# A change to a kernel

A Trainium2 kernel in raw Bass. Each change is traced through the code before it is run; then its result is given, and at the end why.

## The inputs

From the reference program:

~~~python
kernel_name = 'mk_adaln_d1_jaxref_r4_0abbfa'
_drawn_inputs = setup_inputs
def setup_inputs(seed: int=0):
    np.random.seed(seed)
    _w = jnp.asarray
    def _L0_attn_setup():
        import math
        import jax, jax.numpy as jnp
        import numpy as np
        EMB = 256
        HEADS = 16
        HEAD_DIM = EMB // HEADS
        def _srms_norm(x, eps=1e-12):
            dtype = x.dtype
            xf = x.astype(jnp.float32)
            scale = 1.0 / math.sqrt(x.shape[-1])
            n = jnp.linalg.norm(xf * scale, axis=-1, keepdims=True)
            return (xf / jnp.maximum(n, eps)).astype(dtype)
        key = jax.random.key(seed)
        ks = jax.random.split(key, 6)
        b, l = (4, 1024)
        x = jax.random.normal(ks[0], (b, l, EMB), dtype=jnp.float32)
        std = math.sqrt(2.0 / (EMB + EMB))
        Wq = jax.random.normal(ks[1], (EMB, EMB), dtype=jnp.float32) * std
        Wk = jax.random.normal(ks[2], (EMB, EMB), dtype=jnp.float32) * std
        Wv = jax.random.normal(ks[3], (EMB, EMB), dtype=jnp.float32) * std
        Wu = jax.random.normal(ks[4], (EMB, EMB), dtype=jnp.float32) * std
        Wo = jax.random.normal(ks[5], (EMB, EMB), dtype=jnp.float32) * std
        return {'x': x, 'Wq': Wq, 'Wk': Wk, 'Wv': Wv, 'Wu': Wu, 'Wo': Wo}
    _L0_attn_in = _L0_attn_setup()
    def _L0_ffn_setup():
        import jax, jax.numpy as jnp
        import numpy as np
        key = jax.random.key(seed)
        k1, k2, k3, k4 = jax.random.split(key, 4)
        B, T, M = (4, 512, 256)
        E, F = (16, 1024)
        x = jax.random.normal(k1, (B, T, M), dtype=jnp.float32) * 0.02
        Wg = jax.random.normal(k2, (M, E), dtype=jnp.float32) * 0.02
        w1 = jax.random.normal(k3, (E, M, F), dtype=jnp.float32) * 0.02
        w2 = jax.random.normal(k4, (E, F, M), dtype=jnp.float32) * 0.02
        return {'x': x, 'Wg': Wg, 'w1': w1, 'w2': w2}
    _L0_ffn_in = _L0_ffn_setup()
    _L0_c = _w((lambda *s: np.random.randn(*s).astype(np.float32) * 0.05)(4, 256))
    _L0_wmod = _w((lambda *s: np.random.randn(*s).astype(np.float32) * 0.05)(256, 6 * 256) * 256 ** (-0.5))
    _d = {'L0_attn_x': _L0_attn_in['x'], 'L0_attn_Wq': _L0_attn_in['Wq'], 'L0_attn_Wk': _L0_attn_in['Wk'], 'L0_attn_Wv': _L0_attn_in['Wv'], 'L0_attn_Wu': _L0_attn_in['Wu'], 'L0_attn_Wo': _L0_attn_in['Wo'], 'L0_ffn_Wg': _L0_ffn_in['Wg'], 'L0_ffn_w1': _L0_ffn_in['w1'], 'L0_ffn_w2': _L0_ffn_in['w2'], 'L0_c': _L0_c, 'L0_wmod': _L0_wmod}
    _x0 = _d['L0_attn_x']
    _d['L0_attn_x'] = jax.random.normal(jax.random.fold_in(jax.random.key(seed), 1), (4, 2048, 256), dtype=_x0.dtype)
    del _x0
    return _d
def setup_inputs(seed=0):
    import zlib
    import numpy as np
    out = dict(_drawn_inputs(seed))
    spreads = {}
    factors = {'L0_ffn_Wg': 8.0, 'L0_ffn_w1': 8.0, 'L0_ffn_w2': 8.0}
    for name, (base, spread) in spreads.items():
        noise = np.random.default_rng([zlib.crc32(name.encode()), seed]).standard_normal(out[name].shape)
        drawn = base * np.exp(spread * noise) if base else spread * noise
        out[name] = jnp.asarray(drawn.astype(out[name].dtype))
    for name, factor in factors.items():
        out[name] = (out[name] * factor).astype(out[name].dtype)
    return out
~~~

## The kernel

This version passes the check below. Parts that the changes do not touch are left out, as marked.

~~~python
from contextlib import ExitStack
import concourse.bass as bass
from concourse import mybir
ALU = mybir.AluOpType
ACT = mybir.ActivationFunctionType
AX = mybir.AxisListType
F32 = mybir.dt.float32
F32R = mybir.dt.float32r
BF16 = mybir.dt.bfloat16
U32 = mybir.dt.uint32
P = 128
START = 2
def n(count):
    return count + START
def adaln_block_kernel(nc, x, w_kvuq, w_o, w_gate, w_experts, c_t, w_mod, out):
    NBLK, _, XW = x.shape
    D = w_o.shape[2]
    H = D // P
    T = XW // D
    BLK = T * P
    NB = c_t.shape[2]
    PER = NBLK // NB
    E = w_gate.shape[2]
    EW = w_experts.shape[2]
    F = EW // (2 * H)
    NF = F // P
# ... lines 27 to 29 left out
    ROW = 2 * D + 8
    GATE0, TOKEN = 2 * D, 2 * D + NB
    FAR = 65536.0
    LN_EPS, RMS_FLOOR = 1e-5, 1e-12
# ... lines 34 to 39 stand in the diff
            return ctx.enter_context(nc.semaphore(name))
        bank = [ctx.enter_context(nc.psum_tensor(f"bank{i}", [P, 512], F32)) for i in range(8)]
        X = bank[0:2]
# ... lines 43 to 54 stand in the diff
        def asb(name, shape, dt=F32):
            return sb(name, shape, dt, attention)
        before = asb("before", [P, P], BF16)
# ... lines 58 to 72 left out
        c_silu = asb("c_silu", [P, H, NB])
        shift1 = asb("shift1", [P, H, NBLK])
        scale1 = asb("scale1", [P, H, NBLK])
        GA, SB, CB = range(3)
        mods = asb("mods", [P, NB, 3, D])
# ... lines 78 to 96 left out
        kv_lo = asb("kv_lo", [P, H, P], F32R)
# ... lines 98 to 109 stand in the diff
        x1 = asb("x1", [P, T, D])
# ... lines 111 to 131 left out
        picked = asb("picked", [P, T, E])
        place = asb("place", [P, T])
        over = asb("over", [P, T])
        first_slot = asb("first_slot", [P, T])
# ... lines 136 to 148 stand in the diff
        weights_in = sem("weights_in")
        x_in, xr_in = sem("x_in"), sem("xr_in")
# ... lines 151 to 165 stand in the diff
            sem(s) for s in ("att_done", "g_turned", "wo_done", "h2_turned", "logits_done", "places_done"))
        e_turned, hid_done, y_part = sem("e_turned"), sem("hid_done"), sem("y_part")
        xn_done, h_scaled, kv_hi_out, u_out, q_out, sq_out, rms_out = (
            sem(s) for s in ("xn_done", "h_scaled", "kv_hi_out", "u_out", "q_out", "sq_out", "rms_out"))
        gt_hi_out, x1_copied, h2t_out, prob_out = (
            sem(s) for s in ("gt_hi_out", "x1_copied", "h2t_out", "prob_out"))
        e_hi_out, f_hi_out, w_hi_out, factor0_out = (
            sem(s) for s in ("e_hi_out", "f_hi_out", "w_hi_out", "factor0_out"))
# ... lines 174 to 183 left out
        e_lo_done, f_lo_done, w_lo_done, factor_step, scaled_done, token_done = (
            sem(s) for s in ("e_lo_done", "f_lo_done", "w_lo_done", "factor_step", "scaled_done", "token_done"))
        stats1_seen, stats2_seen, scatter_turn = (
            sem(s) for s in ("stats1_seen", "stats2_seen", "scatter_turn"))
        rstd1_step, rstd1_done, h_lo_done, q_lo_done, rstd2_done, res_done = (
            sem(s) for s in ("rstd1_step", "rstd1_done", "h_lo_done", "q_lo_done", "rstd2_done", "res_done"))
        block = ctx.enter_context(nc.Block())
        def run_steps(eng, step, batch_end, last):
# ... lines 192 to 211 left out
        def run_experts(eng, body, last):
            body(0, 0, 0, False, True)
            body(1, 0, 1, True, True)
            with eng.Fori(1, E // 2 - 1) as pair:
                body(2 * pair, pair, 0, True, True)
                body(2 * pair + 1, pair, 1, True, True)
# ... lines 218 to 223 stand in the diff
        @block.sync
# ... lines 225 to 231 stand in the diff
                for e in range(PER):
                    sp.dma_start(slots[s * PER + e], rows[:, :, :]).then_inc(zeros_out, 16)
            def load_x(i):
                sp.wait_ge(xn_done, n(i))
                sp.dma_start(xa[:, :, :], x[i]).then_inc(x_in, 16)
            def swap_x1(j, more):
                sp.wait_ge(x1_done, n(2 * j + 2))
# ... lines 239 to 273 stand in the diff
            start_counts(pool, rstd1_step, rstd1_done, h_lo_done, q_lo_done, rstd2_done, res_done)
# ... lines 275 to 277 left out
            nc.gpsimd.memset(ident[:, :], 0.0).then_inc(tri_made, 1)
# ... lines 279 to 315 left out
            def step(i, b, r, p1, p2, p3, ahead):
# ... lines 317 to 332 left out
            def batch_end(b):
                if isinstance(b, int) and b == 0:
                    split_q(0, 0)
# ... lines 336 to 338 left out
            def scatter_rows(k):
# ... lines 340 to 344 left out
                for t in range(T):
                    nc.gpsimd.indirect_dma_start(
                        dispatched, bass.IndirectOffsetOnAxis(ap=slot_no[:, t:t + 1], axis=0),
                        rows[:, t, :], None, bounds_check=E * CAP - 1, oob_is_err=False).then_inc(rows_out, 16)
            def last(k):
                rstd_second(k)
                scatter_rows(k)
# ... lines 352 to 359 stand in the diff
                pool.wait_ge(x1_out, 16 * NBLK)
# ... lines 361 to 366 left out
            def body(e, pair, y, prev, nxt):
# ... lines 368 to 371 left out
        def _(act):
# ... lines 373 to 380 left out
            def normalise_first(i):
                act.wait_ge(rstd1_done, n(i + 1))
                act.wait_ge(h_turned, n(2 * i))
                for t in range(T):
                    ins = nc.scalar.activation(xn[:, t, :], xa[:, t, :], ACT.Identity, bias=bias1[:, t:t + 1],
                                               scale=rstd1[:, t:t + 1])
                ins.then_inc(xn_done, 1)
# ... lines 388 to 402 left out
            def kv_high(i, t):
                act.wait_ge(kv_done, n(4 * i + t + 1))
                act.wait_ge(kv_summed, n(4 * i + t - 1))
                nc.scalar.activation(k_hi[t % 2][:, :], KV[t % 2][:, 0:D], ACT.Relu)
                nc.scalar.activation(v2[t % 2][:, :, 0:P], KV[t % 2][:, D:2 * D].rearrange("p (c w) -> p c w", c=H),
                                     ACT.Copy).then_inc(kv_hi_out, 1)
# ... lines 409 to 412 left out
            def copy_x1(k):
                act.wait_ge(x1_done, n(2 * k + 2))
                act.wait_ge(rows_out, 16 * (T * k + 1))
                act.wait_ge(zeros_out, 16 * E)
                nc.scalar.activation(rows[:, :, D:2 * D], x1[:, :, :], ACT.Copy).then_inc(x1_copied, 1)
# ... lines 418 to 426 left out
            normalise_first(0)
            scale_h(0)
            def step(i, b, r, p1, p2, p3, ahead):
# ... lines 430 to 436 stand in the diff
                        act.wait_ge(ssq_sum, n(j))
# ... lines 438 to 458 stand in the diff
                    keep_q(i, j, r, 0, p2)
                if p2:
                    for c in range(H):
# ... lines 462 to 467 stand in the diff
                    silu_u(i, r, 1)
                    keep_q(i, j, r, 1, p2)
                if ahead:
# ... lines 471 to 478 left out
            def batch_end(b):
                if isinstance(b, int) and b == 0:
                    q_high(0, 0)
            def last(k):
                copy_x1(k)
# ... lines 484 to 523 stand in the diff
            start_counts(dve, stats1_done, mv1_done, var1_done, kv_lo_done, places_read,
# ... lines 525 to 531 stand in the diff
            def norm_stats_first(i):
                dve.wait_ge(x_in, 16 * (i + 1))
                for t in range(T):
                    ins = nc.vector.bn_stats(stats1[:, t, :], xa[:, t, :])
                ins.then_inc(stats1_done, 1)
                dve.wait_ge(stats1_done, n(i + 1))
                dve.sem_inc(stats1_seen, 1)
                for t in range(T):
                    ins = nc.vector.bn_aggr(mv1[:, t, :], stats1[:, t, :])
                ins.then_inc(mv1_done, 1)
                dve.wait_ge(mv1_done, n(i + 1))
# ... lines 543 to 551 stand in the diff
                                        w4_hi[:, c, :], ALU.subtract).then_inc(w4_lo_done, 1)
            dve.wait_ge(mod_t_done, 1)
            by_row = UB[:, 0:2 * H * NB].rearrange("p (a c b) -> p a c b", a=2, c=H)
            nc.vector.tensor_copy(shift1[:, :, :].rearrange("p c (b r) -> p c b r", r=PER),
                                  by_row[:, 0, :, :].unsqueeze(3).to_broadcast([P, H, NB, PER])).then_inc(mod_t_read, 1)
# ... lines 557 to 559 left out
            def kv_low(i, t):
                dve.wait_ge(kv_hi_out, n(4 * i + t + 1))
                nc.vector.scalar_tensor_tensor(out=k_lo[t % 2][:, :], in0=KV[t % 2][:, 0:D], scalar=0.0,
                                               in1=k_hi[t % 2][:, :], op0=ALU.max, op1=ALU.subtract)
                nc.vector.tensor_tensor(v2[t % 2][:, :, P:2 * P],
                                        KV[t % 2][:, D:2 * D].rearrange("p (c w) -> p c w", c=H),
                                        v2[t % 2][:, :, 0:P], ALU.subtract).then_inc(kv_lo_done, 1)
            def batch_end(b):
# ... lines 568 to 575 left out
                nc.vector.tensor_tensor(kv_a[:, :, :], kv_a[:, :, :], kv_b[:, :, :], ALU.add).then_inc(att_kv_step, 1)
                dve.wait_ge(att_kv_step, n(3 * b + 2))
                nc.vector.tensor_copy(kv_hi[:, :, :], kv_a[:, :, :]).then_inc(att_kv_step, 1)
                dve.wait_ge(att_kv_step, n(3 * b + 3))
# ... lines 580 to 586 stand in the diff
                nc.vector.tensor_copy(wog_hi[:, :, :], wog).then_inc(wog_step, 1)
                dve.wait_ge(wog_step, n(2 * b + 2))
# ... lines 589 to 615 stand in the diff
                    ins = nc.vector.bn_stats(stats2[:, t, :], x1[:, t, :])
# ... lines 617 to 689 left out
            def step(i, b, r, p1, p2, p3, ahead):
                j, k = i - PER, i - PER - 1
                if p3:
                    stats_second(k)
                if p1:
# ... lines 695 to 704 stand in the diff
                        dve.wait_ge(g_turned, n(2 * j))
                        dve.wait_ge(u_out, n(2 * j + pr + 1))
                        dve.wait_ge(sq_out, n(2 * j + pr + 1))
                        nc.vector.tensor_tensor(g[:, 2 * pr:2 * pr + 2, :].rearrange("p t d -> p (t d)"), O[pr][:, :],
                                                u_ring[:, r, 2 * pr:2 * pr + 2, :].rearrange("p t d -> p (t d)"),
                                                ALU.mult).then_inc(gated, 1)
                    nc.vector.tensor_reduce(ssq[:, :], sq[:, :, :].rearrange("p t (h w) -> p (t h) w", w=HEAD),
                                            AX.X, ALU.add).then_inc(ssq_sum, 1)
                    dve.wait_ge(ssq_sum, n(j + 1))
# ... lines 714 to 719 stand in the diff
                if p2:
# ... lines 721 to 737 left out
                if p2:
                    for pr in range(2):
# ... lines 740 to 745 left out
# ... lines 746 to 755 stand in the diff
                modulate(k)
# ... lines 757 to 773 stand in the diff
            def scale_y(e, y):
                dve.wait_ge(y_part, n(NF * (e + 1)))
                dve.wait_ge(factor_step, n((NB - 1) * (e + 1)))
                results_landed(e)
                for pr in range(2):
                    ins = nc.vector.tensor_tensor(res[y][:, 2 * pr:2 * pr + 2, :].rearrange("p t d -> p (t d)"),
                                                  Y[y][pr][:, :],
                                                  factor[:, 2 * pr:2 * pr + 2, :].rearrange("p t d -> p (t d)"), ALU.mult)
# ... lines 782 to 820 stand in the diff
                for c in range(H):
                    for t in range(T):
# ... lines 823 to 829 stand in the diff
                    for kk in range(H):
# ... lines 831 to 836 stand in the diff
# ... lines 837 to 842 left out
            def project_tile(i, t):
# ... lines 844 to 889 left out
            def attend(j, bj):
                pe.wait_ge(att_kv, n(bj + 1))
                pe.wait_ge(q_lo_done, n(2 * j + 2))
                for pr in range(2):
                    pe.wait_ge(x1_done, n(2 * j - 1 + pr))
                    for t in (2 * pr, 2 * pr + 1):
                        for c in range(H):
                            dst = O[pr][:, (t % 2) * D + c * P:(t % 2) * D + (c + 1) * P]
                            nc.tensor.matmul(dst, q_hi[:, c, tile(t)], kv_hi[:, c, :], start=True, stop=False)
                            nc.tensor.matmul(dst, q_hi[:, c, tile(t)], kv_lo[:, c, :], start=False, stop=False)
                            ins = nc.tensor.matmul(dst, q_lo[:, c, tile(t)], kv_hi[:, c, :], start=False, stop=True)
                    ins.then_inc(att_done, 1)
# ... lines 902 to 930 left out
            def count_places(k):
# ... lines 932 to 943 left out
                ins.then_inc(places_done, 1)
            def step(i, b, r, p1, p2, p3, ahead):
# ... lines 946 to 958 stand in the diff
                    turn_h2(k, i if p1 else None)
                if p1:
# ... lines 961 to 973 left out
                if ahead:
                    turn_xn(i + 1, j if p2 else None)
                if p3:
# ... lines 977 to 1044 stand in the diff
    import concourse.bacc as bacc
    from concourse.bass_utils import run_bass_kernel_spmd
    def halves(w):
# ... lines 1048 to 1053 left out
    w1 = np.asarray(L0_ffn_w1).reshape(experts, -1, P, hidden).transpose(0, 2, 1, 3).reshape(experts, P, -1)
    w2 = np.asarray(L0_ffn_w2).reshape(experts, -1, P, d).transpose(0, 2, 1, 3).reshape(experts, P, -1)
# ... lines 1056 to 1071 left out
~~~

## The check

Each version is built for the chip and then run in the instruction-level simulator with its race detector on. The run must end, and the outputs must be finite and agree with the reference within bounds. A version can fail by a data race, a semaphore race, a deadlock, NaN or inf, wrong values, a read of memory that it has not written, or a refusal by the build. The simulator fills memory that was never written with NaN and refuses most reads of bytes that still belong to an earlier tile.

## Change 1, to the kernel above

~~~diff
--- before.py
+++ after.py
@@ -34,6 +34,9 @@
     assert CAP == BLK and H == 2 and T == 4 and PER == 4 and D % HEAD == 0
     dispatched = nc.dram_tensor("dispatched_dram", [E * CAP, ROW], F32, kind="Internal").ap()
     slots = dispatched.rearrange("(e p t) w -> e p (t w)", p=P, t=T)
+    mod_dram = nc.dram_tensor("mod_rows_dram", [NB, 4, D], F32, kind="Internal").ap()
+    slots_rows = dispatched.rearrange("(e p t) w -> e p t w", p=P, t=T)
+    slots_h, slots_x1 = slots_rows[:, :, :, 0:D], slots_rows[:, :, :, D:ROW]
     out_blocks = out.rearrange("(i p t) d -> i p (t d)", p=P, t=T)
     with ExitStack() as ctx:
         def sem(name):
@@ -43,12 +46,13 @@
         KV = bank[2:4]
         UB, KVSUM = bank[4], bank[5]
         O = bank[6:8]
+        HID = KV + X[0:1]
         Y = [[UB, KVSUM], O]
         def sb(name, shape, dt=F32, stack=ctx):
             return stack.enter_context(nc.sbuf_tensor(name, shape, dt))
         ident = sb("ident", [P, P])
         gb_all = sb("gb_all", [P, NB, D])
-        w_raw = sb("w_raw", [P, EW])
+        w_raw = [sb("w_raw0", [P, EW]), None]
         w_hi = [sb("w_hi0", [P, EW], F32R), None]
         w_lo = [sb("w_lo0", [P, EW], F32R), None]
         attention = ExitStack()
@@ -98,12 +102,12 @@
         q_hi = asb("q_hi", [P, H, BLK], F32R)
         q_lo = asb("q_lo", [P, H, BLK], F32R)
         sq = asb("sq", [P, T, D])
-        c_wide = sq[:, :, :].rearrange("p t d -> p (t d)").rearrange("p (h b w) -> p h b w", h=H, b=NB)
         ssq = asb("ssq", [P, T * NH])
         rms = asb("rms", [P, T * NH])
         rrms = asb("rrms", [P, T * NH])
         g = asb("g", [P, T, D])
-        g_size, g_sign = g[:, 0, :], g[:, 1, :]
+        mod_rows = g[0:NB, :, :]
+        g_size, g_sign = sq[0:NB, 0, :], sq[0:NB, 1, :]
         gt_hi = asb("gt_hi", [P, H, BLK], F32R)
         gt_lo = asb("gt_lo", [P, H, BLK], F32R)
         xr = asb("xr", [P, T, D])
@@ -136,13 +140,16 @@
         slot = asb("slot", [P, T])
         slot_no = asb("slot_no", [P, T], U32)
         attention.close()
+        w_raw[1] = sb("w_raw1", [P, EW])
         w_hi[1] = sb("w_hi1", [P, EW], F32R)
         w_lo[1] = sb("w_lo1", [P, EW], F32R)
-        got = [sb(f"got{i}", [P, T, ROW]) for i in range(2)]
+        got_h = [sb(f"got_h{i}", [P, T, D]) for i in range(2)]
+        got_x1 = [sb(f"got_x1{i}", [P, T, ROW - D]) for i in range(2)]
+        GATE1, TOKEN1 = GATE0 - D, TOKEN - D
         e_hi = [sb(f"e_hi{i}", [P, H, BLK], F32R) for i in range(2)]
         e_lo = [sb(f"e_lo{i}", [P, H, BLK], F32R) for i in range(2)]
-        f_hi = [sb(f"f_hi{i}", [P, BLK], F32R) for i in range(2)]
-        f_lo = [sb(f"f_lo{i}", [P, BLK], F32R) for i in range(2)]
+        f_hi = [sb(f"f_hi{i}", [P, BLK], F32R) for i in range(3)]
+        f_lo = [sb(f"f_lo{i}", [P, BLK], F32R) for i in range(3)]
         factor = sb("factor", [P, T, D])
         res = [sb(f"res{i}", [P, T, D]) for i in range(2)]
         token_at = [sb(f"token_at{i}", [P, T], U32) for i in range(2)]
@@ -151,15 +158,16 @@
         zeros_out = sem("zeros_out")
         x1_out = sem("x1_out")
         rows_out = sem("rows_out")
-        w_in = sem("w_in")
-        got_in = [sem("got_in0"), sem("got_in1")]
+        w_in = [sem("w_in0"), sem("w_in1")]
+        h_in = [sem("h_in0"), sem("h_in1")]
+        x1_in = [sem("x1_in0"), sem("x1_in1")]
         res_out = sem("res_out")
         rows_zero, consts_pool, consts_dve = sem("rows_zero"), sem("consts_pool"), sem("consts_dve")
         tri_made = sem("tri_made")
         c_ready, mod_t_done, mod_t_read, w4_hi_done, w4_lo_done = (
             sem(s) for s in ("c_ready", "mod_t_done", "mod_t_read", "w4_hi_done", "w4_lo_done"))
-        c_spread, mod_done, mod_read, g_guard = (
-            sem(s) for s in ("c_spread", "mod_done", "mod_read", "g_guard"))
+        mod_done, g_guard, mod_rows_out, mods_in = (
+            sem(s) for s in ("mod_done", "g_guard", "mod_rows_out", "mods_in"))
         h_turned, kv_done, u_done, q_done, kv_summed = (
             sem(s) for s in ("h_turned", "kv_done", "u_done", "q_done", "kv_summed"))
         att_done, g_turned, wo_done, h2_turned, logits_done, places_done = (
@@ -218,6 +226,8 @@
             body(E - 2, E // 2 - 1, 0, True, True)
             body(E - 1, E // 2 - 1, 1, True, False)
             last(E - 1, E // 2 - 1, 1)
+        def chunk_freed(e, f):
+            return NF * e + (f - 2 if f >= 3 else (-1, 0, 0)[f])
         def start_counts(eng, *sems):
             for s in sems:
                 eng.sem_inc(s, START)
@@ -225,7 +235,7 @@
         def _(sp):
             sp.dma_start(xa[:, :, :], x[0]).then_inc(x_in, 16)
             sp.dma_start(q_ring[:, 0:2, :, :], w_kvuq).then_inc(weights_in, 16)
-            sp.dma_start(w_raw[:, 0:H * 6 * D], w_mod).then_inc(weights_in, 16)
+            sp.dma_start(w_raw[0][:, 0:H * 6 * D], w_mod).then_inc(weights_in, 16)
             sp.dma_start(wo[:, :, :], w_o).then_inc(weights_in, 16)
             sp.wait_ge(rows_zero, 1)
             def zero_slots(s):
@@ -239,35 +249,57 @@
                 sp.dma_start(out_blocks[j], x1[:, :, :]).then_inc(x1_out, 16)
                 if more:
                     sp.dma_start(xr[:, :, :], x[j + 1]).then_inc(xr_in, 16)
+            load_x(1)
+            sp.wait_ge(g_guard, 6)
+            sp.dma_start(mod_dram, mod_rows).then_inc(mod_rows_out, 16)
+            sp.wait_ge(mod_rows_out, 16)
+            sp.dma_start(mods[:, :, :, :], mod_dram[:, 0:3, :].unsqueeze(0).to_broadcast([P, NB, 3, D])).then_inc(mods_in, 16)
+            sp.dma_start(gb_all[:, :, :], mod_dram[:, 3, :].unsqueeze(0).to_broadcast([P, NB, D])).then_inc(mods_in, 16)
             with sp.Fori(0, PER) as s:
-                load_x(s + 1)
+                load_x(s + 2)
                 zero_slots(s)
             sp.dma_start(xr[:, :, :], x[0]).then_inc(xr_in, 16)
-            with sp.Fori(PER, NBLK - 1) as s:
-                load_x(s + 1)
+            sp.wait_ge(mod_done, 2)
+            sp.dma_start(w_raw[0][:, :], w_experts[0]).then_inc(w_in[0], 16)
+            with sp.Fori(PER, NBLK - 2) as s:
+                load_x(s + 2)
                 swap_x1(s - PER, True)
-            sp.wait_ge(mod_done, n(2 * NB))
-            sp.dma_start(w_raw[:, :], w_experts[0]).then_inc(w_in, 16)
-            with sp.Fori(NBLK - 1 - PER, NBLK - 1) as j:
+            with sp.Fori(NBLK - 2 - PER, NBLK - 1) as j:
                 swap_x1(j, True)
             swap_x1(NBLK - 1, False)
             sp.wait_ge(x1_out, 16 * NBLK)
             sp.wait_ge(rows_out, 16 * (NBLK * T + 1))
-            sp.dma_start(got[0][:, :, :], slots[0]).then_inc(got_in[0], 16)
-            sp.dma_start(got[1][:, :, :], slots[1]).then_inc(got_in[1], 16)
-            def load_w(e):
-                sp.wait_ge(w_hi_out, n(4 * e))
-                sp.wait_ge(w_lo_done, n(4 * e))
-                sp.dma_start(w_raw[:, :], w_experts[e]).then_inc(w_in, 16)
-            def load_rows(e, y):
-                sp.wait_ge(res_done, n(e - 1))
-                sp.dma_start(got[y][:, :, :], slots[e]).then_inc(got_in[y], 16)
-            load_w(1)
-            with sp.Fori(1, E // 2) as pair:
-                load_w(2 * pair)
-                load_rows(2 * pair, 0)
-                load_w(2 * pair + 1)
-                load_rows(2 * pair + 1, 1)
+            def load_h(e, y):
+                if not (isinstance(e, int) and e < 2):
+                    sp.wait_ge(e_turned, n(2 * (e - 1)))
+                sp.dma_start(got_h[y][:, :, :], slots_h[e]).then_inc(h_in[y], 16)
+            def load_x1(e, y):
+                if not (isinstance(e, int) and e < 2):
+                    sp.wait_ge(res_done, n(e - 1))
+                sp.dma_start(got_x1[y][:, :, :], slots_x1[e]).then_inc(x1_in[y], 16)
+            def load_w(e, y):
+                if not (isinstance(e, int) and e < 2):
+                    sp.wait_ge(w_hi_out, n(4 * (e - 1)))
+                    sp.wait_ge(w_lo_done, n(4 * (e - 1)))
+                sp.dma_start(w_raw[y][:, :], w_experts[e]).then_inc(w_in[y], 16)
+            load_h(0, 0)
+            load_w(1, 1)
+            load_h(1, 1)
+            load_x1(0, 0)
+            load_x1(1, 1)
+            load_h(2, 0)
+            load_w(2, 0)
+            with sp.Fori(1, E // 2 - 1) as pair:
+                load_x1(2 * pair, 0)
+                load_h(2 * pair + 1, 1)
+                load_w(2 * pair + 1, 1)
+                load_x1(2 * pair + 1, 1)
+                load_h(2 * pair + 2, 0)
+                load_w(2 * pair + 2, 0)
+            load_x1(E - 2, 0)
+            load_h(E - 1, 1)
+            load_w(E - 1, 1)
+            load_x1(E - 1, 1)
             sp.wait_ge(res_out, 16 * (E * T + 1))
         @block.gpsimd
         def _(pool):
@@ -352,8 +384,8 @@
             run_steps(pool, step, batch_end, last)
             def finish(e, pair, y):
                 pool.wait_ge(scaled_done, n(e + 1))
-                pool.wait_ge(got_in[y], 16 * (pair + 1))
-                nc.gpsimd.tensor_tensor(res[y][:, :, :], res[y][:, :, :], got[y][:, :, D:2 * D],
+                pool.wait_ge(x1_in[y], 16 * (pair + 1))
+                nc.gpsimd.tensor_tensor(res[y][:, :, :], res[y][:, :, :], got_x1[y][:, :, 0:D],
                                         ALU.add).then_inc(res_done, 1)
                 pool.wait_ge(token_done, n(e + 1))
                 pool.wait_ge(res_done, n(e + 1))
@@ -430,7 +462,6 @@
                 j, k = i - PER, i - PER - 1
                 if p1:
                     kv_high(i, 0)
-                    kv_high(i, 1)
                 if p2:
                     for pr in range(2):
                         act.wait_ge(att_done, n(2 * j + pr + 1))
@@ -438,21 +469,21 @@
                         nc.scalar.activation(sq[:, 2 * pr:2 * pr + 2, :].rearrange("p t d -> p (t d)"),
                                              O[pr][:, :], ACT.Square).then_inc(sq_out, 1)
                 if p1:
+                    kv_high(i, 1)
                     if p2:
                         act.wait_ge(gated, n(2 * j + 2))
                     silu_u(i, r, 0)
-                    kv_high(i, 2)
-                if p3:
-                    copy_x1(k)
                 if p2:
                     act.wait_ge(ssq_done, n(j + 1))
                     nc.scalar.activation(rms[:, :], ssq[:, :], ACT.Sqrt, scale=1.0 / HEAD).then_inc(rms_out, 1)
                 if p1:
+                    kv_high(i, 2)
+                if p3:
+                    copy_x1(k)
+                if p1:
                     kv_high(i, 3)
                 if p2 and has_next(j):
                     q_high(j + 1, (r + 1) % PER)
-                if ahead:
-                    normalise_first(i + 1)
                 if p3:
                     keep_h2t(k)
                 if p1:
@@ -462,6 +493,8 @@
                         act.wait_ge(g_turned, n(2 * j + c + 1))
                         act.wait_ge(wo_done, n(2 * j))
                         nc.scalar.activation(gt_hi[:, c, :], X[c][:, :], ACT.Copy).then_inc(gt_hi_out, 1)
+                if ahead:
+                    normalise_first(i + 1)
                 if p3:
                     exp_logits(k)
                 if p1:
@@ -484,40 +517,40 @@
                 keep_h2t(k)
                 exp_logits(k)
             run_steps(act, step, batch_end, last)
-            def split_w(e, y, piece):
-                act.wait_ge(w_in, 16 * (e + 1))
-                act.wait_ge(y_part, n(NF * (e - 1)))
+            def split_w(e, pair, y, piece):
+                act.wait_ge(w_in[y], 16 * (pair + 1))
+                act.wait_ge(hid_done if piece < 2 else y_part, n(NF * (e - 1)))
                 part = slice(piece * EW // 4, (piece + 1) * EW // 4)
-                nc.scalar.activation(w_hi[y][:, part], w_raw[:, part], ACT.Copy).then_inc(w_hi_out, 1)
-            def rows_high(e, y):
-                for c in range(H):
-                    act.wait_ge(e_turned, n(2 * e + c + 1))
-                    act.wait_ge(hid_done, n(NF * (e - 1)))
-                    nc.scalar.activation(e_hi[y][:, c, :], X[c][:, :], ACT.Copy).then_inc(e_hi_out, 1)
-            act.wait_ge(w_in, 16)
+                nc.scalar.activation(w_hi[y][:, part], w_raw[y][:, part], ACT.Copy).then_inc(w_hi_out, 1)
+            def rows_high(e, y, c):
+                act.wait_ge(e_turned, n(2 * e + c + 1))
+                act.wait_ge(hid_done, n(NF * (e - 1)))
+                nc.scalar.activation(e_hi[y][:, c, :], X[1][:, :], ACT.Copy).then_inc(e_hi_out, 1)
+            act.wait_ge(mods_in, 32)
+            act.wait_ge(w_in[0], 16)
             for piece in range(4):
                 part = slice(piece * EW // 4, (piece + 1) * EW // 4)
-                nc.scalar.activation(w_hi[0][:, part], w_raw[:, part], ACT.Copy).then_inc(w_hi_out, 1)
-            act.wait_ge(e_turned, n(1))
-            nc.scalar.activation(e_hi[0][:, 0, :], X[0][:, :], ACT.Copy).then_inc(e_hi_out, 1)
-            act.wait_ge(e_turned, n(2))
-            nc.scalar.activation(e_hi[0][:, 1, :], X[1][:, :], ACT.Copy).then_inc(e_hi_out, 1)
+                nc.scalar.activation(w_hi[0][:, part], w_raw[0][:, part], ACT.Copy).then_inc(w_hi_out, 1)
+            for c in range(H):
+                act.wait_ge(e_turned, n(c + 1))
+                nc.scalar.activation(e_hi[0][:, c, :], X[1][:, :], ACT.Copy).then_inc(e_hi_out, 1)
             def body(e, pair, y, prev, nxt):
+                next_pair = pair + 1 if y else pair
                 for f in range(NF):
                     act.wait_ge(hid_done, n(NF * e + f + 1))
-                    act.wait_ge(y_part, n(NF * e + f - 1))
-                    nc.scalar.activation(f_hi[f % 2][:, :], KV[f % 2][:, :], ACT.Relu).then_inc(f_hi_out, 1)
-                    if nxt and f % 2 == 1:
-                        split_w(e + 1, 1 - y, f // 2)
-                    if f == 2:
+                    act.wait_ge(y_part, n(chunk_freed(e, f)))
+                    nc.scalar.activation(f_hi[f % 3][:, :], HID[f % 3][:, :], ACT.Relu).then_inc(f_hi_out, 1)
+                    if nxt and f < 4:
+                        split_w(e + 1, next_pair, 1 - y, f)
+                    if f == 3:
                         act.wait_ge(scaled_done, n(e))
-                        act.wait_ge(got_in[y], 16 * (pair + 1))
+                        act.wait_ge(x1_in[y], 16 * (pair + 1))
                         for t in range(T):
                             ins = nc.scalar.activation(factor[:, t, :], gb_all[:, 0, :], ACT.Copy,
-                                                       scale=got[y][:, t, GATE0:GATE0 + 1])
+                                                       scale=got_x1[y][:, t, GATE1:GATE1 + 1])
                         ins.then_inc(factor0_out, 1)
-                    if nxt and f == NF - 1:
-                        rows_high(e + 1, 1 - y)
+                    if nxt and f in (5, 7):
+                        rows_high(e + 1, 1 - y, (f - 5) // 2)
             run_experts(act, body, lambda e, pair, y: None)
         @block.vector
         def _(dve):
@@ -525,7 +558,7 @@
                          att_kv, att_kv_step, wog_step, wog_done, gated, ssq_sum, ssq_done, rrms_done, g_done,
                          gt_lo_done, x1_done, stats2_done, mv2_done, var2_done, xc_done, h2_done,
                          route_step, shifted_done, chosen_done, slot_step, slots_done,
-                         e_lo_done, f_lo_done, w_lo_done, factor_step, scaled_done, token_done, mod_read)
+                         e_lo_done, f_lo_done, w_lo_done, factor_step, scaled_done, token_done)
             nc.vector.memset(exponent[:, :], -0.5).then_inc(consts_dve, 1)
             nc.vector.memset(ones[:, :], 1.0).then_inc(consts_dve, 1)
             nc.vector.memset(seen[:, :], 0.0).then_inc(consts_dve, 1)
@@ -543,9 +576,6 @@
                 nc.vector.tensor_scalar(neg_mean1[:, :], mv1[:, :, 0], -1.0, None, ALU.mult)
                 nc.vector.tensor_scalar(var1[:, :], mv1[:, :, 1], LN_EPS, None, ALU.add).then_inc(var1_done, 1)
             norm_stats_first(0)
-            dve.wait_ge(c_ready, 1)
-            nc.vector.tensor_copy(c_wide,
-                                  c_silu[:, :, :].unsqueeze(3).to_broadcast([P, H, NB, P])).then_inc(c_spread, 1)
             for c in range(H):
                 dve.wait_ge(w4_hi_done, c + 1)
                 nc.vector.tensor_tensor(w4_lo[:, c, :], q_ring[:, c, :, :].rearrange("p h w -> p (h w)"),
@@ -580,7 +610,7 @@
                 nc.vector.tensor_tensor(kv_lo[:, :, :], kv_a[:, :, :], kv_hi[:, :, :],
                                         ALU.subtract).then_inc(att_kv, 1)
                 dve.wait_ge(wo_done, n(2 * PER * b))
-                dve.wait_ge(g_guard, 6 * NB)
+                dve.wait_ge(mods_in, 32)
                 ga = mods[:, b, GA, :].unsqueeze(1).to_broadcast([P, H, D])
                 nc.vector.tensor_tensor(wog, wo[:, :, :], ga, ALU.mult).then_inc(wog_step, 1)
                 dve.wait_ge(wog_step, n(2 * b + 1))
@@ -589,27 +619,21 @@
                 nc.vector.tensor_tensor(wog_lo[:, :, :], wog, wog_hi[:, :, :],
                                         ALU.subtract).then_inc(wog_done, 1)
             def make_mods():
-                guards = 0
-                for b in range(NB):
-                    for half in range(2):
-                        dve.wait_ge(mod_done, n(2 * b + half + 1))
-                        g_psum, s_psum = (O[half][:, 0:D], O[half][:, D:2 * D]) if half == 0 else (
-                            O[half][:, D:2 * D], O[half][:, 0:D])
-                        g_out = gb_all[:, b, :] if half else mods[:, b, GA, :]
-                        if guards:
-                            dve.wait_ge(g_guard, guards)
-                        nc.vector.tensor_scalar(g_size, g_psum, 0.25, None, ALU.max)
-                        nc.vector.tensor_scalar(g_sign, g_psum, 0.0, 2.0, ALU.is_ge,
-                                                ALU.mult).then_inc(g_guard, 1)
-                        nc.vector.tensor_scalar(mods[:, b, CB if half else SB, :], s_psum,
-                                                1.0 if half else 0.0, None, ALU.add).then_inc(mod_read, 1)
-                        dve.wait_ge(g_guard, guards + 1)
-                        nc.vector.scalar_tensor_tensor(out=g_size, in0=g_psum, scalar=-1.0, in1=g_size,
-                                                       op0=ALU.mult, op1=ALU.max).then_inc(g_guard, 1)
-                        dve.wait_ge(g_guard, guards + 2)
-                        nc.vector.scalar_tensor_tensor(out=g_out, in0=g_sign, scalar=-1.0, in1=g_size,
-                                                       op0=ALU.add, op1=ALU.mult).then_inc(g_guard, 1)
-                        guards += 3
+                for half in range(2):
+                    dve.wait_ge(mod_done, half + 1)
+                    halves = O[half][0:NB, 0:D], O[half][0:NB, D:2 * D]
+                    g_psum, s_psum = halves[half], halves[1 - half]
+                    nc.vector.tensor_scalar(g_size, g_psum, 0.25, None, ALU.max)
+                    nc.vector.tensor_scalar(g_sign, g_psum, 0.0, 2.0, ALU.is_ge, ALU.mult).then_inc(g_guard, 1)
+                    nc.vector.tensor_scalar(mod_rows[:, 1 + half, :], s_psum, 1.0 if half else 0.0, None, ALU.add)
+                    dve.wait_ge(g_guard, 3 * half + 1)
+                    nc.vector.scalar_tensor_tensor(out=g_size, in0=g_psum, scalar=-1.0, in1=g_size,
+                                                   op0=ALU.mult, op1=ALU.max).then_inc(g_guard, 1)
+                    dve.wait_ge(g_guard, 3 * half + 2)
+                    nc.vector.scalar_tensor_tensor(out=mod_rows[:, 3 * half, :], in0=g_sign, scalar=-1.0, in1=g_size,
+                                                   op0=ALU.add, op1=ALU.mult).then_inc(g_guard, 1)
+                    dve.wait_ge(g_guard, 3 * half + 3)
+            make_mods()
             def stats_second(k):
                 dve.wait_ge(x1_done, n(2 * k + 2))
                 for t in range(T):
@@ -695,10 +719,6 @@
                     kv_low(i, 0)
                 if p3:
                     centre(k)
-                if p1:
-                    kv_low(i, 1)
-                if ahead:
-                    norm_stats_first(i + 1)
                 if p2:
                     for pr in range(2):
                         dve.wait_ge(att_done, n(2 * j + pr + 1))
@@ -714,6 +734,10 @@
                     nc.vector.tensor_scalar(ssq[:, :], ssq[:, :], HEAD * RMS_FLOOR ** 2, None,
                                             ALU.max).then_inc(ssq_done, 1)
                 if p1:
+                    kv_low(i, 1)
+                if ahead:
+                    norm_stats_first(i + 1)
+                if p1:
                     kv_low(i, 2)
                 if p3:
                     modulate(k)
@@ -746,10 +770,6 @@
                         nc.vector.tensor_tensor(x1[:, 2 * pr:2 * pr + 2, :].rearrange("p t d -> p (t d)"), O[pr][:, :],
                                                 xr[:, 2 * pr:2 * pr + 2, :].rearrange("p t d -> p (t d)"),
                                                 ALU.add).then_inc(x1_done, 1)
-            def batch_end_all(b):
-                if isinstance(b, int) and b == 0:
-                    make_mods()
-                batch_end(b)
             def last(k):
                 stats_second(k)
                 centre(k)
@@ -757,17 +777,16 @@
                 shift_logits(k)
                 choose(k)
                 number_slots(k)
-            run_steps(dve, step, batch_end_all, last)
+            run_steps(dve, step, batch_end, last)
             def split_w(e, y, piece):
                 dve.wait_ge(w_hi_out, n(4 * e + piece + 1))
                 part = slice(piece * EW // 4, (piece + 1) * EW // 4)
-                nc.vector.tensor_tensor(w_lo[y][:, part], w_raw[:, part], w_hi[y][:, part],
+                nc.vector.tensor_tensor(w_lo[y][:, part], w_raw[y][:, part], w_hi[y][:, part],
                                         ALU.subtract).then_inc(w_lo_done, 1)
-            def rows_low(e, y):
-                for c in range(H):
-                    dve.wait_ge(e_hi_out, n(2 * e + c + 1))
-                    nc.vector.tensor_tensor(e_lo[y][:, c, :], X[c][:, :], e_hi[y][:, c, :],
-                                            ALU.subtract).then_inc(e_lo_done, 1)
+            def rows_low(e, y, c):
+                dve.wait_ge(e_hi_out, n(2 * e + c + 1))
+                nc.vector.tensor_tensor(e_lo[y][:, c, :], X[1][:, :], e_hi[y][:, c, :],
+                                        ALU.subtract).then_inc(e_lo_done, 1)
             def results_landed(e):
                 if not (isinstance(e, int) and e < 2):
                     dve.wait_ge(res_out, 16 * (T * (e - 1) + 1))
@@ -782,39 +801,40 @@
                 ins.then_inc(scaled_done, 1)
             for piece in range(4):
                 split_w(0, 0, piece)
-            rows_low(0, 0)
+            for c in range(H):
+                rows_low(0, 0, c)
             def body(e, pair, y, prev, nxt):
                 for f in range(NF):
                     dve.wait_ge(f_hi_out, n(NF * e + f + 1))
-                    nc.vector.scalar_tensor_tensor(out=f_lo[f % 2][:, :], in0=KV[f % 2][:, :], scalar=0.0,
-                                                   in1=f_hi[f % 2][:, :], op0=ALU.max,
+                    nc.vector.scalar_tensor_tensor(out=f_lo[f % 3][:, :], in0=HID[f % 3][:, :], scalar=0.0,
+                                                   in1=f_hi[f % 3][:, :], op0=ALU.max,
                                                    op1=ALU.subtract).then_inc(f_lo_done, 1)
-                    if nxt and f % 2 == 1:
-                        split_w(e + 1, 1 - y, f // 2)
-                    if prev and f == 0:
+                    if nxt and f < 4:
+                        split_w(e + 1, 1 - y, f)
+                    if prev and f == 2:
                         scale_y(e - 1, 1 - y)
-                    if f == 2:
-                        dve.wait_ge(got_in[y], 16 * (pair + 1))
+                    if f == 3:
+                        dve.wait_ge(x1_in[y], 16 * (pair + 1))
                         results_landed(e)
-                        nc.vector.tensor_scalar(token_at[y][:, :], got[y][:, :, TOKEN], FAR, None,
+                        nc.vector.tensor_scalar(token_at[y][:, :], got_x1[y][:, :, TOKEN1], FAR, None,
                                                 ALU.add).then_inc(token_done, 1)
-                    if 3 <= f < 3 + NB - 1:
-                        row = f - 2
+                    if 4 <= f < 4 + NB - 1:
+                        row = f - 3
                         dve.wait_ge(factor0_out, n(e + 1))
                         dve.wait_ge(factor_step, n((NB - 1) * e + row - 1))
                         for t in range(T):
                             ins = nc.vector.scalar_tensor_tensor(
                                 out=factor[:, t, :], in0=gb_all[:, row, :],
-                                scalar=got[y][:, t, GATE0 + row:GATE0 + row + 1],
+                                scalar=got_x1[y][:, t, GATE1 + row:GATE1 + row + 1],
                                 in1=factor[:, t, :], op0=ALU.mult, op1=ALU.add)
                         ins.then_inc(factor_step, 1)
-                    if nxt and f == NF - 1:
-                        rows_low(e + 1, 1 - y)
+                    if nxt and f in (5, 7):
+                        rows_low(e + 1, 1 - y, (f - 5) // 2)
             run_experts(dve, body, lambda e, pair, y: scale_y(e, y))
         @block.tensor
         def _(pe):
             start_counts(pe, h_turned, kv_done, u_done, q_done, kv_summed, att_done, g_turned, wo_done,
-                         h2_turned, logits_done, places_done, e_turned, hid_done, y_part, mod_done)
+                         h2_turned, logits_done, places_done, e_turned, hid_done, y_part)
             def tile(t):
                 return slice(t * P, (t + 1) * P)
             def turn(src, done):
@@ -823,7 +843,7 @@
                         ins = nc.tensor.transpose(X[c][:, tile(t)], src[:, t, c * P:(c + 1) * P], ident[:, :])
                     ins.then_inc(done, 1)
             pe.wait_ge(c_ready, 1)
-            wm = w_raw[:, 0:H * 6 * D].rearrange("p (k w) -> p k w", k=H)
+            wm = w_raw[0][:, 0:H * 6 * D].rearrange("p (k w) -> p k w", k=H)
             for a in range(2):
                 for c in range(H):
                     at = (a * H + c) * NB
@@ -831,6 +851,12 @@
                         ins = nc.tensor.matmul(UB[:, at:at + NB], wm[:, kk, a * D + c * P:a * D + (c + 1) * P],
                                                c_silu[:, kk, :], start=(kk == 0), stop=(kk == H - 1))
             ins.then_inc(mod_t_done, 1)
+            for half in range(2):
+                for kk in range(H):
+                    ins = nc.tensor.matmul(O[half][0:NB, :], c_silu[:, kk, :],
+                                           wm[:, kk, 2 * D * (half + 1):2 * D * (half + 2)],
+                                           start=(kk == 0), stop=(kk == H - 1))
+                ins.then_inc(mod_done, 1)
             def turn_xn(i, j):
                 pe.wait_ge(xn_done, n(i + 1))
                 if j is None:
@@ -946,13 +972,13 @@
                 j, k = i - PER, i - PER - 1
                 if p1:
                     project_tile(i, 0)
+                if p2:
+                    attend(j, b - 1)
+                if p1:
                     project_tile(i, 1)
                     sum_kv(i, b, r, 0)
-                if p2:
-                    attend(j, b - 1)
-                if p1:
+                    project_tile(i, 2)
                     sum_kv(i, b, r, 1)
-                    project_tile(i, 2)
                     project_tile(i, 3)
                     sum_kv(i, b, r, 2)
                 if p3:
@@ -977,68 +1003,59 @@
                     count_places(k)
                 if p2:
                     project_out(j, b - 1, k if p3 else None)
-            def batch_end(b):
-                if isinstance(b, int) and b == 0:
-                    spread_mods()
-            def spread_mods():
-                pe.wait_ge(c_spread, 1)
-                for b in range(NB):
-                    for half in range(2):
-                        if b:
-                            pe.wait_ge(mod_read, n(2 * b - 1 + half))
-                            pe.wait_ge(g_guard, 6 * b - 4 + 3 * half)
-                        for kk in range(H):
-                            ins = nc.tensor.matmul(O[half][:, :], c_wide[:, kk, b, :],
-                                                   wm[:, kk, 2 * D * (half + 1):2 * D * (half + 2)],
-                                                   start=(kk == 0), stop=(kk == H - 1))
-                        ins.then_inc(mod_done, 1)
-                pe.wait_ge(g_guard, 6 * NB)
-                pe.wait_ge(mod_read, n(2 * NB))
             def last(k):
                 turn_h2(k, None)
                 logits(k, None)
                 count_places(k)
-            run_steps(pe, step, batch_end, last)
-            def turn_rows(e, pair, y):
-                pe.wait_ge(got_in[y], 16 * (pair + 1))
-                pe.wait_ge(e_lo_done, n(2 * e))
-                turn(got[y], e_turned)
+            run_steps(pe, step, lambda b: None, last)
+            def turn_rows(e, pair, y, c):
+                pe.wait_ge(h_in[y], 16 * (pair + 1))
+                pe.wait_ge(e_lo_done, n(2 * e + c))
+                for t in range(T):
+                    ins = nc.tensor.transpose(X[1][:, tile(t)], got_h[y][:, t, c * P:(c + 1) * P], ident[:, :])
+                ins.then_inc(e_turned, 1)
             def hidden(e, y, f):
-                pe.wait_ge(f_lo_done, n(NF * e + f - 1))
+                pe.wait_ge(f_lo_done, n(chunk_freed(e, f)))
                 m = 0
                 for w, a in ((w_hi, e_hi), (w_lo, e_hi), (w_hi, e_lo)):
                     w1 = w[y][:, 0:H * F].rearrange("p (c f) -> p c f", c=H)
                     for c in range(H):
-                        ins = nc.tensor.matmul(KV[f % 2][:, :], w1[:, c, f * P:(f + 1) * P], a[y][:, c, :],
+                        ins = nc.tensor.matmul(HID[f % 3][:, :], w1[:, c, f * P:(f + 1) * P], a[y][:, c, :],
                                                start=(m == 0), stop=(m == 3 * H - 1))
                         m += 1
                 ins.then_inc(hid_done, 1)
             def partial_y(e, y, f):
                 pe.wait_ge(f_lo_done, n(NF * e + f + 1))
+                if f == 0:
+                    pe.wait_ge(w_lo_done, n(4 * e + 4))
+                    pe.wait_ge(scaled_done, n(e - 1))
                 for t in range(T):
                     dst = Y[y][t // 2][:, (t % 2) * D:(t % 2 + 1) * D]
                     m = 0
                     for a, w in ((f_hi, w_hi), (f_hi, w_lo), (f_lo, w_hi)):
                         w2 = w[y][:, H * F:2 * H * F].rearrange("p (f d) -> p f d", f=NF)
-                        ins = nc.tensor.matmul(dst, a[f % 2][:, tile(t)], w2[:, f, :],
+                        ins = nc.tensor.matmul(dst, a[f % 3][:, tile(t)], w2[:, f, :],
                                                start=(f == 0 and m == 0 and t % 2 == 0),
                                                stop=(f == NF - 1 and m == 2), skip_group_check=True)
                         m += 1
                 ins.then_inc(y_part, 1)
-            turn_rows(0, 0, 0)
+            for c in range(H):
+                turn_rows(0, 0, 0, c)
             def body(e, pair, y, prev, nxt):
                 pe.wait_ge(e_lo_done, n(2 * e + 2))
-                pe.wait_ge(w_lo_done, n(4 * e + 4))
+                pe.wait_ge(w_lo_done, n(4 * e + 2))
                 for f in range(NF):
                     hidden(e, y, f)
-                    if f == 1 and prev:
-                        pe.wait_ge(scaled_done, n(e - 1))
-                    if f:
-                        partial_y(e, y, f - 1)
-                    if f == NF - 2 and nxt:
-                        turn_rows(e + 1, pair + 1 if y else pair, 1 - y)
+                    if f >= 2:
+                        partial_y(e, y, f - 2)
+                    elif prev:
+                        partial_y(e - 1, 1 - y, NF - 2 + f)
+                    if nxt and f in (4, 6):
+                        turn_rows(e + 1, pair + 1 if y else pair, 1 - y, (f - 4) // 2)
+            def last_shares(e, pair, y):
+                partial_y(e, y, NF - 2)
                 partial_y(e, y, NF - 1)
-            run_experts(pe, body, lambda e, pair, y: None)
+            run_experts(pe, body, last_shares)
 def kernel(L0_attn_x, L0_attn_Wq, L0_attn_Wk, L0_attn_Wv, L0_attn_Wu, L0_attn_Wo, L0_ffn_Wg, L0_ffn_w1,
            L0_ffn_w2, L0_c, L0_wmod):
     import numpy as np
~~~

### Trace

1. Hunks in order.
 - DRAM and layout: adds `mod_dram`, `slots_h`, `slots_x1`, `HID = KV + X[0:1]`, and a second `w_raw`. `mod_rows` is on `g`; `g_size/g_sign` are on `sq`. `got` becomes `got_h` and `got_x1`; `f_hi/f_lo` become three deep.
 - Semaphores: `w_in[2]`, `h_in[2]`, `x1_in[2]`, `mod_rows_out`, `mods_in`; `c_spread` and `mod_read` go. `chunk_freed` is new.
 - SP: `load_x` runs one block ahead; modulation rows make a DRAM round trip; the expert loads are split.
 - Pool: `finish` reads `got_x1`.
 - ACT and DVE: steps reordered, `make_mods` moved to the start, expert rotation over three banks, row turning only in `X[1]`.
 - PE: modulation matmuls at the start, attend after tile 0, expert shares lag two chunks and cross into the next expert.

2. Modulation matmuls. `O[half][0:NB, :]` has lhsT [128,4] and rhs [128,512]: one bank of fp32. `mod_done` has left `start_counts`, and the waits are `half + 1` on DVE and `2` on SP, so the counts agree. Columns `2*D*(half+1)` for half 1 end at 6D, inside `wm`. Does SP overwrite `w_raw[0]` too soon? It waits `mod_done` 2, and the earlier UB matmuls are ahead on the same queue; the Trainium skill (TensorE page) says matmuls complete in program order. Closed.

3. `make_mods` values. Half 0: gate from columns 0:D to row 0 (GA), shift from D:2D to row 1 (SB). Half 1: gate from D:2D to row 3, scale from 0:D plus 1.0 to row 2 (CB). `mod_dram[:, 0:3]` goes to `mods` and row 3 to `gb_all`. The mapping equals the old one. Each `scalar_tensor_tensor` has at most one PSUM input, and every operand starts at partition 0. Dependent steps wait 3h+1, 3h+2, 3h+3. The SP store waits `g_guard` 6; the plain row writes precede increments on DVE's FIFO. Closed.

4. Are `g` and `sq` reused before these rows leave? DVE's first `g` write is in p2, after `batch_end(0)` waits `mods_in, 32`. SP issues both loads only after `mod_rows_out` 16, so the store has read `g`. ACT's first Square waits `att_done`, PE waits `att_kv`, and DVE raises that after `make_mods`. The same chain frees the O banks. `gb_all` is read by ACT after its own `mods_in` wait. The two DMAs share `mods_in`, but only the total 32 is awaited. The removed `c_ready` wait is still implied: `mod_done` comes from PE after `c_ready`. Closed.

5. SP `load_x`, NBLK=16. Blocks 0 and 1 are loaded first; s=0..3 loads 2..5; s=4..13 loads 6..15. Swaps are 0..9, then 10..14, then 15. Iteration 4 waits `xn_done` n(6), raised by `normalise_first(5)` in step 4, then x1 of block 0, also step 4. Step 5 needs block 6, already issued. xr for block 1 follows swap 0, and step 5 needs it at its end. No cycle. Every `load_x` waits until xa's previous block is normalised.

6. Step reordering. PE: tile 0, attend, tile 1, sum 0, tile 2, sum 1, tile 3. `kv_high(2)` waits `kv_summed` n(4i+1), which is sum 0, issued before tile 2. `kv_high(3)` waits sum 1, issued before tile 3. ACT squares O after `kv_high(0)`; DVE gates after `kv_low(0)`; then both take tile 1. `silu_u(i,r,0)` waits `gated`, which needs attention, the Squares ahead of it on ACT, the earlier turn of `g` and older u. `ssq_done` needs no tile 1. Could the delayed `normalise_first` block `g_turned`? `turn_xn` takes j, and PE orders it after the turn of `g`, ahead of `project_out`. `project_tile` and Pool's step are left out, so their inner waits are not checked here; DVE still raises `var1_done` before `modulate`.

7. Region after `attention.close()`: `w_raw1` takes old attention bytes. `load_w(1,1)` follows the waits for all `x1_out` and `rows_out`; the final scatters depend on the final slots, copied x1 and probabilities. `load_h` and `load_x1` stand behind the same waits. The tail of `number_slots` is left out. Expert memory totals about 157 KiB, far from the limit.

8. Chunk rotation, NF=8. Slots are 0,1,2,0,1,2,0,1. `chunk_freed(e,f)`: f=3 gives 8e+1 (chunk 0); f=0 gives 8e-1 (previous chunk 6); f=1 gives 8e (chunk 7); f=2 gives 8e, stricter than chunk 5's 8e-2. PE: hidden(e,0), share(e-1,6), hidden(e,1), share(e-1,7), hidden(e,2), share(e,0). ACT at f=0 waits `y_part` n(8e-1), raised right after hidden(e,0); at f=1, n(8e); at f=3, n(8e+1), already issued at f=2. No cycle. With e=0 the waits are n(-1), n(0), n(0), met by START=2. The last expert's shares come from `last_shares`.

9. Weights. For e+1, pieces 0 and 1 are w1 columns 0:2048 and wait `hid_done` n(8e): the last hidden of e-1. Pieces 2 and 3 wait `y_part` n(8e): share(e-1,7). PE waits `w_lo_done` n(4e+2) before hidden and n(4e+4) before share 0. `load_w(e)` waits both counts at 4(e-1), the end of e-2's split. `next_pair` gives 16 for expert 1 and 32 for expert 2. Good.

10. Row turning. PE at f=4 fills `X[1]` with c=0, ACT and DVE empty it at f=5, and PE at f=6 waits `e_lo_done` n(2(e+1)+1). DVE's f=5 needs only hidden 5. `load_h(e)` waits `e_turned` n(2(e-1)): both turns of e-2. `HID[2]` is `X[0]`, a different bank from `X[1]`, so no bank collision follows.

11. Y, factor and x1. Share(e,0) waits `scaled_done` n(e-1), which is e-2 on the same pair of banks. `scale_y(e-1)` at f=2 waits `y_part` n(8e), issued at PE's f=1. ACT rewrites `factor` at f=3 after `scaled_done` n(e). Factor rows 1..3 run at f=4..6. `load_x1(e)` waits `res_done` n(e-1), after token, factor and add of e-2. `GATE1=256` and `TOKEN1=260` lie in the 264-wide row.

12. SP expert order, pair p: x1(2p) waits the result of 2p-2, made in body 2p-1; w(2p+1) is needed in body 2p. x1(2p+1) waits body 2p's scaling; h and w of 2p+2 are needed in body 2p+1. Heads and tails cover 0..E-1 once. No deadlock.

13. Forecast: no fault found. The riskiest access is the three-bank HID and f rotation across the expert boundary, closed by `chunk_freed` in `hidden` and in ACT's `y_part` wait. The residual risk is in the left-out Pool steps and the last use of attention buffers.

Verdict before the run: it passes the check (chance of passing: 86 in 100).

### Result

The version passed the check.

## Why change 1 passed

A near version read memory that it had not written, or went out of bounds:

~~~text
RuntimeError: Attempt to read data for psum tensor bank6 (id: 7) accessed memory that's uninitialized
~~~

From that version to this one:

~~~diff
--- before.py
+++ after.py
@@ -835,5 +835,5 @@
         def _(pe):
             start_counts(pe, h_turned, kv_done, u_done, q_done, kv_summed, att_done, g_turned, wo_done,
-                         h2_turned, logits_done, places_done, e_turned, hid_done, y_part, mod_done)
+                         h2_turned, logits_done, places_done, e_turned, hid_done, y_part)
             def tile(t):
                 return slice(t * P, (t + 1) * P)
~~~

The new modulation path could most easily break on the counts of `mod_done`. PE raises it once per half with `ins.then_inc(mod_done, 1)`. DVE waits `dve.wait_ge(mod_done, half + 1)`, and SP waits `sp.wait_ge(mod_done, 2)` before it refills `w_raw[0]`. These are bare targets, without `n()`. They hold only if the semaphore starts at 0.

The near version still listed `mod_done` in PE's `start_counts`, which adds `START = 2`. After that addition, targets 1 and 2 are met before any modulation matmul. `make_mods` now stands early on DVE, so it can read `O[0]`, which is `bank6`, before PE has written it. The message names `bank6`; the reader is likely `nc.vector.tensor_scalar(g_size, g_psum, 0.25, None, ALU.max)`. SP's guard on `w_raw[0]` was void as well, but no run shows its effect.

The old kernel also started `mod_done` at 2, but its waits were `n(2 * b + half + 1)` and `n(2 * NB)`, which add the same 2. Here the list ends at `y_part`, so the first gate needs the finished matmuls of half 0. The rule, that a count started at START must be waited on through `n()`, comes from the code; the message confirms the read.

On a chip. No chip run of this version is shown, and a pass in the simulator leaves that open.

The trace in hindsight. The forecast was right. Step 2 decided it: it saw that `mod_done` had left `start_counts` and matched the waits to bare counts. Step 13 ranks the HID rotation as riskiest instead.

Step 10 is false in "DVE's f=5 needs only hidden 5". That trip waits `f_hi_out` n(8e+6), and ACT's f=5 waits `y_part` n(8e+3), share(e,2), which PE issues at f=4. The row work before `rows_low` also waits `factor0_out` n(e+1) and `factor_step` n(3e+1). No cycle results.

Step 6 rested on left-out `project_tile` and Pool lines, and step 7 on the unprinted tail of `number_slots`. The pass settles those doubts for the simulator.

To carry over. When a change moves a semaphore's waits from offset counts such as `n(...)` to bare counts, check that the semaphore also leaves the list that gives it its starting value, and check every engine that waits on it.
